# A change to a kernel

A Trainium2 kernel in raw Bass. Each change is traced through the code before it is run; then its result is given, and at the end why.

## The inputs

The reference program's inputs, by name, type and shape:

~~~text
L0_attn_a_x: float32 [4, 1024, 128]
L0_attn_a_w_qkv: float32 [384, 128]
L0_attn_a_w_fc: float32 [128, 128]
L0_attn_a_b_fc: float32 [128]
L0_attn_a_gamma: float32 [128]
L0_attn_a_beta: float32 [128]
L0_attn_b_Wq: float32 [128, 1024]
L0_attn_b_Wk: float32 [128, 512]
L0_attn_b_Wv: float32 [128, 512]
L0_attn_b_Wo: float32 [1024, 128]
L0_ffn_gate_w: float32 [128, 8]
L0_ffn_w1: float32 [8, 128, 512]
L0_ffn_w2: float32 [8, 512, 128]
~~~

## The kernel

This version passes the check below. Parts that the changes do not touch are left out, as marked.

~~~python
import concourse.bass as bass
from concourse import mybir
from contextlib import ExitStack
F32 = mybir.dt.float32
F16 = mybir.dt.float16
BF16 = mybir.dt.bfloat16
U32 = mybir.dt.uint32
ALU = mybir.AluOpType
ACT = mybir.ActivationFunctionType
AX_X = mybir.AxisListType.X
P = 128
B, S = 4, 1024
T = S // P
# ... lines 14 to 16 left out
E = 8
FC = 4
CAP = 2 * S // E
CH = CAP // P
ROWS = E * B
SCALE = float(P) ** -0.5
EPS = 1e-5
ONE = 8
WS = 64.0
class Steps:
    def __init__(self, sem):
        self.sem, self.base, self.n, self.outer = sem, ONE, 0, []
    @property
    def at(self):
        return self.base + self.n
    def step(self, instruction, n=1):
        instruction.then_inc(self.sem, n)
        self.n += n
        return self.at
    def expect(self, n=1):
        self.n += n
        return self.at
# ... lines 39 to 41 left out
    def leave(self, rounds):
        base, n, per = self.outer.pop()
        assert self.n == per, (self.sem, self.n)
        self.base, self.n = base, n + rounds * per
def flat(ap):
    return ap.rearrange("p a b -> p (a b)")
class Net:
# ... lines 49 to 51 left out
    def sb(self, ctx, name, shape, dt=F32):
        self.n += 1
        return ctx.enter_context(self.nc.sbuf_tensor(f"{name}_{self.n}", shape, dt))
    def ps(self, ctx, name, shape, dt=F32):
        self.n += 1
        return ctx.enter_context(self.nc.psum_tensor(f"{name}_{self.n}", shape, dt))
    def sem(self, ctx, name):
        self.n += 1
        return ctx.enter_context(self.nc.semaphore(f"{name}_{self.n}"))
    def makers(self, ctx):
        self.stage_sems = []
        def sem(name, swdge=False):
            if swdge:
                return self.sem(ctx, name)
            self.stage_sems.append(self.sem(ctx, name))
            return self.stage_sems[-1]
        return (lambda *a: self.sb(ctx, *a)), (lambda *a: self.ps(ctx, *a)), sem
    def raise_sems(self):
        with self.nc.Block() as block:
            @block.sync
            def _(sp):
                for s in self.stage_sems:
                    sp.sem_inc(s, ONE)
def load_stage(net, d):
# ... lines 76 to 85 left out
    with ExitStack() as tmp:
# ... lines 87 to 90 left out
        with nc.Block() as block:
            @block.sync
            def _(sp):
                for k in parts:
                    sp.dma_start(raw[k][:], d[k]).then_inc(s_raw[k], 16)
                x_tiles = d["x"].rearrange("(t p) c -> p t c", p=P)
                n = 0
                for b in range(B):
                    sp.dma_start(net.x[:, b * T:(b + 1) * T, :], x_tiles[:, b * T:(b + 1) * T, :]).then_inc(s_rest, 16)
                    n += 16
                for k in plain:
                    sp.dma_start(net.w[k][:], d[k]).then_inc(s_rest, 16)
                    n += 16
                sp.wait_ge(s_rest, n)
            @block.scalar
            def _(act):
                for k in parts:
                    act.wait_ge(s_raw[k], 16)
                    nc.scalar.activation(net.hi[k][:], raw[k][:], ACT.Copy, scale=WS).then_inc(s_hi, 1)
            @block.vector
            def _(dve):
                for i, k in enumerate(parts):
                    dve.wait_ge(s_raw[k], 16)
                    dve.wait_ge(s_hi, i + 1)
                    nc.vector.scalar_tensor_tensor(net.lo[k][:], raw[k][:], WS, net.hi[k][:], ALU.mult, ALU.subtract)
def norm_stats(nc, dve, done, sem_var, sem_std, stats, work, mean, rstd, src, n, loop):
    loop(n, lambda i, k: nc.vector.bn_stats(stats[:, bass.ds(i, 1), :].rearrange("p a b -> p (a b)"), src(i)))
    dve.wait_ge(done.sem, done.at)
# ... lines 119 to 123 left out
    dve.wait_ge(done.sem, done.at)
    done.step(nc.vector.tensor_scalar(mean, total, 0.5, None, op0=ALU.mult))
    done.step(nc.vector.tensor_tensor(sq, diff, diff, ALU.mult))
    dve.wait_ge(done.sem, done.at)
    done.step(nc.vector.tensor_scalar(sq, sq, 0.25, EPS, op0=ALU.mult, op1=ALU.add))
    dve.wait_ge(done.sem, done.at)
    sem_var.step(nc.vector.scalar_tensor_tensor(var, var, 1.0 / P, sq, ALU.mult, ALU.add))
    dve.wait_ge(sem_std.sem, sem_std.expect())
    done.step(nc.vector.reciprocal(rstd, var))
    dve.wait_ge(done.sem, done.at)
# ... lines 134 to 142 left out
def attention_a(net):
    nc, w = net.nc, net.w
    with ExitStack() as ctx:
        sb, ps, sem = net.makers(ctx)
# ... lines 147 to 161 left out
        psT = ps("psT", [P, S])
        psS = [ps(f"psS{i}", [P, S]) for i in range(2)]
        psC = ps("psC", [P, 512])
        s_var, s_std = sem("var"), sem("std")
        s_dve, s_pool = sem("dve"), sem("pool")
# ... lines 167 to 172 left out
        with nc.Block() as block:
            @block.tensor
            def _(pe):
                pe.matmul(psC[:, 0:P], w["wq_a"][:], w["wk_a"][:], start=True, stop=True).then_inc(s_g, 1)
                with pe.Fori(0, B) as b:
# ... lines 178 to 184 left out
                    pe.matmul(psC[:, P:P + 1], w["wv_aT"][:], xsum[:], start=True, stop=True).then_inc(s_v, 1)
                    pe.wait_ge(s_vb, ONE + b + 1)
                    pe.matmul(psC[:, 2 * P:3 * P], vsum_b[:], w["wfc_T"][:], start=True, stop=True).then_inc(s_c, 1)
                    pe.wait_ge(s_xhi, ONE + b + 1)
                    pe.wait_ge(s_xlo, ONE + b + 1)
                    for c in range(2):
                        cols = slice(c * 512, (c + 1) * 512)
                        for i, (l, r) in enumerate(((g_hi, xT_hi), (g_hi, xT_lo), (g_lo, xT_hi))):
                            last = pe.matmul(psT[:, cols], l[:], r[:, cols], start=(i == 0), stop=(i == 2))
# ... lines 194 to 196 left out
                    for t in range(T):
                        pe.wait_ge(s_exp, ONE + b * T + t - 1) if t >= 1 else pe.wait_ge(s_exp, ONE + b * T)
                        rows = slice(t * P, (t + 1) * P)
                        for c in range(2):
                            cols = slice(c * 512, (c + 1) * 512)
                            for i, (l, r) in enumerate(((qg_hi, xT_hi), (qg_hi, xT_lo), (qg_lo, xT_hi))):
                                last = pe.matmul(psS[t % 2][:, cols], l[:, rows], r[:, cols],
                                                 start=(i == 0), stop=(i == 2))
                        last.then_inc(s_s, 1)
            @block.vector
            def _(dve):
# ... lines 208 to 210 left out
                done.step(nc.vector.scalar_tensor_tensor(g_lo[:], psC[:, 0:P], WS, g_hi[:], ALU.mult, ALU.subtract))
                stats_of_x(net, dve, done, var, std, stats, work, mean[:], rstd[:])
                hvar, hstd = Steps(s_hvar), Steps(s_hstd)
                with dve.Fori(0, B) as b:
# ... lines 215 to 218 left out
                    for t in range(T):
                        i = b * T + t
                        nc.vector.tensor_scalar(xs[:, t, :], net.x[:, bass.ds(i, 1), :].rearrange("p a b -> p (a b)"),
                                                mean[:, bass.ds(i, 1)], rstd[:, bass.ds(i, 1)],
                                                op0=ALU.subtract, op1=ALU.mult).then_inc(s_xs, 1)
                    dve.wait_ge(s_xT, ONE + b + 1)
                    nc.vector.reduce_sum(xsum[:], psT[:], AX_X).then_inc(s_xsum, 1)
                    dve.wait_ge(s_xhi, ONE + b + 1)
                    dve.wait_ge(s_s, ONE + b * T)
                    nc.vector.tensor_tensor(xT_lo[:], psT[:], xT_hi[:], ALU.subtract).then_inc(s_xlo, 1)
                    dve.wait_ge(s_v, ONE + b + 1)
                    done.step(nc.vector.tensor_copy(vsum[:], psC[:, P:P + 1]))
                    dve.wait_ge(done.sem, done.at)
                    nc.vector.tensor_copy(vsum_b[:], vsum[:].to_broadcast([P, P])).then_inc(s_vb, 1)
                    dve.wait_ge(s_c, ONE + b + 1)
                    done.step(nc.vector.tensor_copy(crow[:], psC[:, 2 * P:3 * P]))
                    dve.wait_ge(s_qg, ONE + b + 1)
                    dve.wait_ge(s_qghi, ONE + b + 1)
                    nc.vector.tensor_tensor(qg_lo[:], psT[:], qg_hi[:], ALU.subtract).then_inc(s_qglo, 1)
                    for t in range(T):
                        dve.wait_ge(s_s, ONE + b * T + t + 1)
                        done.step(nc.vector.reduce_max(nmax[:, t:t + 1], psS[t % 2][:], AX_X, negate=True))
                        dve.wait_ge(done.sem, done.at)
                        nc.vector.tensor_scalar(nbias[:, t:t + 1], nmax[:, t:t + 1], SCALE / WS, None,
                                                op0=ALU.mult).then_inc(s_nb, 1)
                    dve.wait_ge(s_exp, ONE + (b + 1) * T)
                    done.step(nc.vector.reciprocal(rinv[:], rowsum[:]))
                    dve.wait_ge(done.sem, done.at)
                    done.step(nc.vector.tensor_tensor(wsum[:], rinv[:], rowsum[:], ALU.mult))
                    dve.wait_ge(done.sem, done.at)
                    for t in range(T):
                        done.step(nc.vector.scalar_tensor_tensor(h[:, t, :], crow[:], wsum[:, t:t + 1], xs[:, t, :],
                                                                 ALU.mult, ALU.add))
                    dve.wait_ge(done.sem, done.at)
                    done.step(nc.vector.tensor_tensor(h[:], h[:], w["bfc"][:, None, :].to_broadcast([P, T, P]), ALU.add))
                    dve.wait_ge(done.sem, done.at)
# ... lines 255 to 259 left out
                    dve.wait_ge(s_pool, ONE + 3 * b)
                    for t in range(T):
                        nc.vector.tensor_scalar(hn[:, t, :], h[:, t, :], hmean[:, t:t + 1], hrstd[:, t:t + 1],
                                                op0=ALU.subtract, op1=ALU.mult).then_inc(s_hn, 1)
                    for steps in (done, hvar, hstd):
                        steps.leave(B)
            @block.scalar
            def _(act):
                act.wait_ge(s_g, ONE + 1)
                nc.scalar.activation(g_hi[:], psC[:, 0:P], ACT.Copy, scale=WS).then_inc(s_ghi, 1)
                act.wait_ge(s_var, ONE + 1)
                nc.scalar.activation(work[:, 2, :], work[:, 2, :], ACT.Sqrt).then_inc(s_std, 1)
                with act.Fori(0, B) as b:
                    act.wait_ge(s_xsum, ONE + b + 1)
                    act.wait_ge(s_s, ONE + b * T)
                    nc.scalar.activation(xT_hi[:], psT[:], ACT.Copy).then_inc(s_xhi, 1)
                    act.wait_ge(s_qg, ONE + b + 1)
                    nc.scalar.activation(qg_hi[:], psT[:], ACT.Copy).then_inc(s_qghi, 1)
                    for t in range(T):
                        act.wait_ge(s_nb, ONE + b * T + t + 1)
                        if t >= 2:
                            act.wait_ge(s_exp, ONE + b * T + t - 1)
                        else:
                            act.wait_ge(s_exp, ONE + b * T)
                        nc.scalar.activation(prob[:, t % 2, :], psS[t % 2][:], ACT.Exp, bias=nbias[:, t:t + 1],
                                             scale=SCALE / WS, accum_out=rowsum[:, t:t + 1]).then_inc(s_exp, 1)
                    act.wait_ge(s_hvar, ONE + b + 1)
                    nc.scalar.activation(hwork[:, 2, :], hwork[:, 2, :], ACT.Sqrt).then_inc(s_hstd, 1)
            @block.gpsimd
            def _(pool):
                with pool.Fori(0, B) as b:
                    rows = net.x[:, bass.ds(b * T, T), :]
                    pool.wait_ge(s_hn, ONE + (b + 1) * T)
                    nc.gpsimd.tensor_tensor(hn[:], hn[:], w["gamma"][:, None, :].to_broadcast([P, T, P]), ALU.mult).then_inc(s_pool, 1)
                    pool.wait_ge(s_pool, ONE + b * 3 + 1)
                    nc.gpsimd.tensor_tensor(hn[:], hn[:], w["beta"][:, None, :].to_broadcast([P, T, P]), ALU.add).then_inc(s_pool, 1)
                    pool.wait_ge(s_pool, ONE + b * 3 + 2)
                    nc.gpsimd.tensor_tensor(rows, rows, hn[:], ALU.add).then_inc(s_pool, 1)
def ffn(net, xn_dram, out=None):
    with ExitStack() as ctx:
        idx = net.sb(ctx, "idx", [P, CH, ROWS], U32)
        token = net.sb(ctx, "token", [P, CH, ROWS])
        weight = net.sb(ctx, "weight", [P, CH, ROWS])
        ffn_route(net, xn_dram, idx, token, weight)
        ffn_experts(net, xn_dram, idx, token, weight, out)
def ffn_route(net, xn_dram, idx, token, weight):
    nc, w = net.nc, net.w
# ... lines 307 to 312 stand in the diff
        sb, ps, sem = net.makers(ctx)
        stats, work = sb("stats", [P, NT, 6]), sb("work", [P, 4, NT])
        mean, rstd = sb("mean", [P, NT]), sb("rstd", [P, NT])
        xs = [sb(f"xs{i}", [P, T, P]) for i in range(2)]
        xT = [sb(f"xT{i}", [P, S]) for i in range(2)]
# ... lines 318 to 340 stand in the diff
        with nc.Block() as block:
            @block.sync
            def _(sp):
                for b in range(B):
                    sp.wait_ge(s_xs, ONE + (b + 1) * T)
                    sp.dma_start(xn_tiles[:, b * T:(b + 1) * T, :], xs[b % 2][:]).then_inc(s_xn[b % 2], 16)
                for i in range(2):
                    sp.wait_ge(s_xn[i], ONE + 16 * B // 2)
            @block.tensor
            def _(pe):
                for b in range(B):
                    pe.wait_ge(s_xs, ONE + (b + 1) * T)
                    if b >= 2:
                        pe.wait_ge(s_xTs, ONE + b - 1)
                    for t in range(T):
                        last = pe.transpose(psT[b % 2][:, t * P:(t + 1) * P], xs[b % 2][:, t, :], w["ident"][:])
                    last.then_inc(s_xT, 1)
                    pe.wait_ge(s_xTs, ONE + b + 1)
                    if b:
                        pe.wait_ge(s_lgs, ONE + b)
                    for t in range(T):
                        last = pe.matmul(psL[:, t * E:(t + 1) * E], xT[b % 2][:, t * P:(t + 1) * P], w["gate"][:],
                                         start=True, stop=True)
                    last.then_inc(s_lg, 1)
                def count(mask):
                    for t in range(T):
                        last = pe.matmul(psC[:, 0:ROWS], w["ones"][:], mask[:, t, :], start=(t == 0), stop=(t == T - 1))
                    last.then_inc(s_count, 1)
                def rank(mask):
                    for t in range(T):
                        for i in range(t + 1):
# ... lines 372 to 394 stand in the diff
                nc.scalar.activation(work[:, 2, :], work[:, 2, :], ACT.Sqrt).then_inc(s_std, 1)
                for b in range(B):
                    act.wait_ge(s_xT, ONE + b + 1)
                    if b >= 2:
                        act.wait_ge(s_lg, ONE + b - 1)
                    nc.scalar.activation(xT[b % 2][:], psT[b % 2][:], ACT.Copy).then_inc(s_xTs, 1)
                act.wait_ge(s_sub, ONE + 1)
                nc.scalar.activation(prob[:], prob[:], ACT.Exp).then_inc(s_exp, 1)
            @block.vector
            def _(dve):
                done, var, std, mask, used = Steps(s_dve), Steps(s_var), Steps(s_std), Steps(s_mask), Steps(s_used)
                counts = Steps(s_count)
                def settle():
                    dve.wait_ge(done.sem, done.at)
                stats_of_x(net, dve, done, var, std, stats, work, mean[:], rstd[:])
                for b in range(B):
                    if b >= 2:
                        dve.wait_ge(s_xT, ONE + b - 1)
                        dve.wait_ge(s_xn[b % 2], ONE + 16 * (b // 2))
                    for t in range(T):
                        i = b * T + t
                        nc.vector.tensor_scalar(xs[b % 2][:, t, :], net.x[:, i, :], mean[:, i:i + 1], rstd[:, i:i + 1],
                                                op0=ALU.subtract, op1=ALU.mult).then_inc(s_xs, 1)
                for b in range(B):
                    dve.wait_ge(s_lg, ONE + b + 1)
                    nc.vector.tensor_copy(logits[:, b * T:(b + 1) * T, :].rearrange("p t e -> p (t e)"),
                                          psL[:, 0:T * E]).then_inc(s_lgs, 1)
                dve.wait_ge(s_lgs, ONE + B)
                done.step(nc.vector.reduce_max(top[:], logits[:], AX_X))
# ... lines 424 to 430 stand in the diff
                settle()
                done.step(nc.vector.reciprocal(tot[:], tot[:]))
                settle()
                for b in range(B):
                    rows = slice(b * T, (b + 1) * T)
# ... lines 436 to 472 stand in the diff
                                                         ALU.is_ge, ALU.mult))
# ... lines 474 to 488 stand in the diff
                dve.wait_ge(s_rank, ONE + 1)
                ranks = psR[:, 0:T * ROWS].rearrange("p (t r) -> p t r", t=T)
                done.step(nc.vector.tensor_tensor(slot[:], ranks, over_tiles(room), ALU.is_le))
                settle()
                done.step(nc.vector.tensor_tensor(equal[:], slot[:], equal[:], ALU.mult))
                settle()
                mask.step(nc.vector.tensor_tensor(taken[:], above[:], equal[:], ALU.add))
                dve.wait_ge(s_mask, mask.at)
                dve.wait_ge(s_rank, ONE + 2)
                done.step(nc.vector.tensor_tensor(slot[:], ranks, taken[:], ALU.mult))
# ... lines 499 to 520 stand in the diff
    LOOK = 2
    XB = 4
    UNITS = B * E
    with ExitStack() as ctx:
        sb, ps, sem = net.makers(ctx)
        xg = [sb(f"xg{i}", [P, CH, P]) for i in range(XB)]
        xg_hi, xg_lo = ([sb(f"xg_{n}{i}", [P, CAP], F16) for i in range(2)] for n in ("hi", "lo"))
        hid = [sb(f"hid{i}", [P, FC * CAP]) for i in range(2)]
        hid_hi, hid_lo = ([sb(f"hid_{n}{i}", [P, FC, CAP], F16) for i in range(2)] for n in ("hi", "lo"))
        y_hi, y_lo = ([sb(f"y_{n}{i}", [P, CH, P], F16) for i in range(2)] for n in ("hi", "lo"))
        place = [sb(f"place{i}", [P, CH, S], F16) for i in range(2)]
        rounded = sb("rounded", [P, S], BF16)
        psX = ps("psX", [P, 512])
        psH = [ps(f"psH{i}", [P, FC * CAP]) for i in range(2)]
        psY = ps("psY", [P, 512])
        psA = ps("psA", [P, S])
# ... lines 537 to 543 left out
        with nc.Block() as block:
            @block.gpsimd
            def _(pool):
                for n in range(UNITS + LOOK):
                    if n >= XB:
                        pool.wait_ge(s_xT, ONE + n - XB + 1)
                    r = n % UNITS
                    for c in range(CH):
                        pool.indirect_dma_start(xg[n % XB][:, c, :], None, xn_dram,
                                                bass.IndirectOffsetOnAxis(ap=idx[:, c, r:r + 1], axis=0)
                                                ).then_inc(s_xg[n % XB], 16)
            @block.tensor
            def _(pe):
                def turn(b, u):
                    pe.wait_ge(s_xg[u % XB], 16 * CH * (b * (E // XB) + u // XB + 1))
                    pe.wait_ge(s_xlo, ONE + b * E + u)
                    for c in range(CH):
                        last = pe.transpose(psX[:, c * P:(c + 1) * P], xg[u % XB][:, c, :], w["ident"][:])
                    last.then_inc(s_xT, 1)
                def up(b, u):
                    pe.wait_ge(s_xlo, ONE + b * E + u + 1)
                    pe.wait_ge(s_gelu, ONE + b * E + u - 1)
                    for f in range(FC):
                        col = (u % E * FC + f) * P
                        for i, (l, r) in enumerate(((net.hi, xg_hi), (net.hi, xg_lo), (net.lo, xg_hi))):
                            last = pe.matmul(psH[u % 2][:, f * CAP:(f + 1) * CAP], l["w1"][:, col:col + P], r[u % 2][:],
                                             start=(i == 0), stop=(i == 2))
                    last.then_inc(s_h, 1)
                def down(b, u):
                    pe.wait_ge(s_hlo, ONE + b * E + u + 1)
                    pe.wait_ge(s_ylo, ONE + b * E + u)
                    for c in range(CH):
# ... lines 576 to 582 left out
                def back(b, u):
# ... lines 584 to 587 left out
                    for t in range(T):
                        for c in range(CH):
                            for i, r in enumerate((y_hi, y_lo)):
                                last = pe.matmul(psA[:, t * P:(t + 1) * P], place[u % 2][:, c, t * P:(t + 1) * P],
                                                 r[u % 2][:, c, :], start=(u == 0 and t % 4 == 0 and c == 0 and i == 0),
                                                 stop=(u == E - 1 and c == CH - 1 and i == 1), skip_group_check=True)
                    last.then_inc(s_back, 1)
                for u in range(LOOK):
                    turn(0, u)
                    up(0, u)
                with pe.Fori(0, B) as b:
                    for u in range(E):
                        turn(b, u + LOOK)
                        down(b, u)
                        up(b, u + LOOK)
                        back(b, u)
            @block.scalar
            def _(act):
                def cast(b, u):
                    act.wait_ge(s_xT, ONE + b * E + u + 1)
                    act.wait_ge(s_h, ONE + b * E + u - 1)
                    nc.scalar.activation(xg_hi[u % 2][:], psX[:, 0:CAP], ACT.Copy).then_inc(s_xhi, 1)
                def gelu(b, u):
                    act.wait_ge(s_h, ONE + b * E + u + 1)
                    act.wait_ge(s_hlo, ONE + b * E + u - 1)
                    nc.scalar.activation(hid[u % 2][:], psH[u % 2][:], ACT.Gelu_apprx_tanh,
                                         scale=1.0 / WS).then_inc(s_gelu, 1)
                def weigh(b, u):
                    act.wait_ge(s_y, ONE + b * E + u + 1)
                    act.wait_ge(s_back, ONE + b * E + u - 1)
                    for c in range(CH):
                        nc.scalar.activation(y_hi[u % 2][:, c, :], psY[:, c * P:(c + 1) * P], ACT.Copy,
                                             scale=weight[:, c, bass.ds(b * E + u, 1)]).then_inc(s_yhi, 1)
                for u in range(LOOK):
                    cast(0, u)
                    gelu(0, u)
                with act.Fori(0, B) as b:
                    for u in range(E):
                        cast(b, u + LOOK)
                        weigh(b, u)
                        gelu(b, u + LOOK)
            @block.vector
            def _(dve):
                def low(b, u):
                    dve.wait_ge(s_xhi, ONE + b * E + u + 1)
                    nc.vector.tensor_tensor(xg_lo[u % 2][:], psX[:, 0:CAP], xg_hi[u % 2][:], ALU.subtract).then_inc(s_xlo, 1)
                def split(b, u):
# ... lines 635 to 638 left out
                    nc.vector.tensor_tensor(hid_lo[u % 2][:].rearrange("p f s -> p (f s)"), hid[u % 2][:],
                                            hid_hi[u % 2][:].rearrange("p f s -> p (f s)"), ALU.subtract).then_inc(s_hlo, 1)
# ... lines 641 to 643 left out
                        last = nc.vector.tensor_scalar(place[u % 2][:, c, :], w["iota"][:], token[:, c, bass.ds(b * E + u, 1)],
                                                       None, op0=ALU.is_equal)
                    last.then_inc(s_place, 1)
                def weigh_low(b, u):
                    dve.wait_ge(s_yhi, ONE + CH * (b * E + u + 1))
# ... lines 649 to 656 left out
                with dve.Fori(0, B) as b:
# ... lines 658 to 665 left out
                    rows = net.x[:, bass.ds(b * T, T), :]
                    nc.vector.tensor_tensor(rows, rows, rounded[:].rearrange("p (t c) -> p t c", t=T),
                                            ALU.add).then_inc(s_added, 1)
            @block.sync
            def _(sp):
                if out is not None:
                    out_tiles = out.rearrange("(t p) c -> p t c", p=P)
                    for b in range(B):
                        sp.wait_ge(s_added, ONE + b + 1)
                        sp.dma_start(out_tiles[:, b * T:(b + 1) * T, :], net.x[:, b * T:(b + 1) * T, :]).then_inc(s_out, 16)
                    sp.wait_ge(s_out, ONE + 16 * B)
def attention_b(net):
# ... lines 678 to 691 left out
    with ExitStack() as ctx:
        sb, ps, sem = net.makers(ctx)
# ... lines 694 to 706 left out
        psT = ps("psT", [P, S])
# ... lines 708 to 721 left out
        def until(eng, s, b, per, n):
            if isinstance(b, int) and b * per + n <= 0:
                return
            eng.wait_ge(s, ONE + b * per + n)
        def pe_scores(pe, b, a, z):
            g, q, j = unit(a, z)
            r, width, k = j % 2, (q + 1) * P, slot_of(a)
            bank, rows = score_bank(k, z), slice(q * P, (q + 1) * P)
# ... lines 730 to 740 left out
        def pe_proj(pe, b, k, n):
# ... lines 742 to 745 left out
            if i < GROUP + 1:
                key, col = ("wk", j * P) if i == 0 else ("wq", (j * GROUP + i - 1) * P)
                for c in range(2):
                    cols = bass.ds(seq * S + c * 512, 512)
# ... lines 750 to 774 left out
        def pe_turn(pe, b, a, z):
            g, q, j = unit(a, z)
            until(pe, s_p[z], b, NP, a + 1)
            for c in range(0, q + 1, 4):
                n = CHUNKS * a + (2 if z else c // 4)
                until(pe, s_Ts, b, CHUNKS * NP, n - 1)
                for i in range(c, min(q + 1, c + 4)):
                    at = n % 2 * 512 + (i - c) * P
# ... lines 783 to 797 left out
        def dve_xT_low(dve, b):
            dve.wait_ge(s_xhi, ONE + b + 1)
            nc.vector.tensor_tensor(xT_lo[:, b * S:(b + 1) * S], psT[:], xT_hi[:, b * S:(b + 1) * S],
                                    ALU.subtract).then_inc(s_xlo, 1)
        def dve_rope(dve, b, k, n):
# ... lines 803 to 807 left out
            nc.vector.tensor_tensor(by_cos[m % 2][:], src[:], w["cos"][:], ALU.mult).then_inc(s_rope, 1)
            for lo, hi in ((0, HALF), (HALF, 0)):
                nc.vector.tensor_tensor(by_sin[m % 2][lo:lo + HALF, :], src[hi:hi + HALF, :], w["sin"][hi:hi + HALF, :],
                                        ALU.mult).then_inc(s_rope, 1)
        def dve_max(dve, b, a, z, done):
# ... lines 813 to 816 left out
            dve.wait_ge(done.sem, done.at)
            nc.vector.tensor_scalar(nbias[:, z, a % NP:a % NP + 1], nmax[:, z, a % NP:a % NP + 1], SCALE / (WS * WS), None,
                                    op0=ALU.mult).then_inc(s_nb[z], 1)
        def dve_divide(dve, b, a, z, done):
# ... lines 821 to 823 left out
            dve.wait_ge(done.sem, done.at)
            p = prob[z][a % 2][:, 0:(q + 1) * P]
            nc.vector.tensor_scalar(p, p, rinv[:, z, a % NP:a % NP + 1], 1.0 / WS, op0=ALU.mult, op1=ALU.mult).then_inc(s_p[z], 1)
# ... lines 827 to 866 left out
        with nc.Block() as block:
            @block.tensor
            def _(pe):
# ... lines 870 to 901 left out
            def _(dve):
# ... lines 903 to 907 left out
                for b in range(B):
                    if b >= 2:
                        dve.wait_ge(s_xT, ONE + b - 1)
                    for t in range(T):
                        i = b * T + t
                        nc.vector.tensor_scalar(xs_of(b)[:, t * P:(t + 1) * P], net.x[:, i, :], mean[:, i:i + 1],
                                                rstd[:, i:i + 1], op0=ALU.subtract, op1=ALU.mult).then_inc(s_xs, 1)
# ... lines 915 to 921 left out
                with dve.Fori(0, B) as b:
# ... lines 923 to 933 left out
                    for c in range(2):
                        until(dve, s_y, b, 2, c + 1)
                        rows = net.x[:, bass.ds(b * T + c * 4, 4), :]
                        nc.vector.tensor_tensor(rows, psT[:, c * 512:(c + 1) * 512].rearrange("p (t c) -> p t c", t=4), rows,
                                                ALU.add).then_inc(s_ys, 1)
            @block.gpsimd
            def _(pool):
                R = GROUP + 1
                def rotate(n, i, r):
                    m = (r * R + i) % 2
                    cos, sin, hi, lo = by_cos[m], by_sin[m], qk_hi[r][i], qk_lo[r][i]
                    if i == 0 and not isinstance(n, int):
                        pool.wait_ge(s_s[0], ONE + n * PAIRS - PAIRS)
                        pool.wait_ge(s_s[1], ONE + n * PAIRS - PAIRS)
                    pool.wait_ge(s_rope, ONE + 3 * (n * R + i + 1))
                    nc.gpsimd.tensor_tensor(hi[:], cos[:], sin[:], ALU.add).then_inc(s_rsum, 1)
                    nc.gpsimd.tensor_tensor(cos[:], cos[:], sin[:], ALU.add).then_inc(s_rsum, 1)
                    pool.wait_ge(s_rsum, ONE + 2 * (n * R + i + 1))
                    nc.gpsimd.tensor_tensor(lo[:], cos[:], hi[:], ALU.subtract).then_inc(s_rot, 1)
                for i in range(R):
                    rotate(0, i, 0)
                with pool.Fori(0, B * NKV // 2) as h:
                    for r in range(2):
                        for i in range(R):
                            rotate(2 * h + r + 1, i, 1 - r)
            @block.scalar
            def _(act):
                act.wait_ge(s_var, ONE + 1)
                nc.scalar.activation(work[:, 2, :], work[:, 2, :], ACT.Sqrt).then_inc(s_std, 1)
                for b in range(B):
                    act.wait_ge(s_xT, ONE + b + 1)
                    nc.scalar.activation(xT_hi[:, b * S:(b + 1) * S], psT[:], ACT.Copy).then_inc(s_xhi, 1)
                for k in range(-PROJ, LOOK):
                    act_take(act, 0, k)
                act_exp(act, 0, 0, 1)
                with act.Fori(0, B) as b:
                    for k in range(STEPS):
                        kind, a = SLOTS[k]
                        if kind == "pair":
                            act_probT(act, b, a, 0)
                            act_exp(act, b, a + 1, 1)
                            act_probT(act, b, a, 1)
                        act_take(act, b, k + LOOK)
                        if kind == "pair":
                            act_oT(act, b, a)
# ... lines 979 to 1028 left out
~~~

## The check

Each version is built for the chip and then run in the instruction-level simulator with its race detector on. The run must end, and the outputs must be finite and agree with the reference within bounds. A version can fail by a data race, a semaphore race, a deadlock, NaN or inf, wrong values, a read of memory that it has not written, or a refusal by the build. The simulator fills memory that was never written with NaN and refuses most reads of bytes that still belong to an earlier tile.

## Change 1, to the kernel above

~~~diff
--- before.py
+++ after.py
@@ -307,6 +307,12 @@
     PARTS = 3
     UP = 2.0 ** 15
     COLS = 1 + PARTS
+    FINE = 32
+    COARSE = CAP // FINE
+    QUARTERS = P // FINE
+    GROUPS = ROWS // QUARTERS
+    BITS = 11
+    ROUND = 1.5 * 2.0 ** 23
     LEAST = 2.0 ** -126
     MANTISSA = 23
     with ExitStack() as ctx:
@@ -318,23 +324,36 @@
         logits, prob = sb("logits", [P, NT, E]), sb("prob", [P, NT, E])
         pairs = sb("pairs", [P, T, ROWS])
         top, tot = sb("top", [P, NT]), sb("tot", [P, NT])
-        reach, trial, step, passed = (sb(n, [P, ROWS]) for n in ("reach", "trial", "step", "passed"))
+        trial, higher, lower, step, passed = (sb(n, [P, ROWS]) for n in ("trial", "higher", "lower", "step", "passed"))
         above, equal, taken = (sb(n, [P, T, ROWS], F16) for n in ("above", "equal", "taken"))
         room, slot, part = sb("room", [P, ROWS]), sb("slot", [P, T, ROWS]), sb("part", [P, T, ROWS])
-        cols = sb("cols", [P, T, ROWS, COLS], F16)
-        to_slot = [sb(f"to_slot{i}", [P, T, CAP], F16) for i in range(2)]
+        whole = sb("whole", [P, T, ROWS])
+        coarse, fine = sb("coarse", [P, T, ROWS], F16), sb("fine", [P, T, ROWS], F16)
+        cols = sb("cols", [P, B, T * E, COLS], F16)
+        is_coarse, is_fine = sb("is_coarse", [P, B, T * E, COARSE], F16), sb("is_fine", [P, B, T * E, FINE], F16)
+        moved = sb("moved", [P, B, T * E, COLS, COARSE], F16)
+        summed = sb("summed", [P, GROUPS, QUARTERS, COARSE])
         psT = [ps(f"psT{i}", [P, S]) for i in range(2)]
         psL = ps("psL", [P, 512])
         psC = ps("psC", [P, 512])
         psR = ps("psR", [P, 512])
-        psI = ps("psI", [P, 512])
+        lists = psT[0][:].rearrange("p (g q k c) -> p g q k c", g=GROUPS, q=QUARTERS, k=COLS)
         s_var, s_std, s_dve = sem("var"), sem("std"), sem("dve")
         s_xs, s_xT, s_xTs, s_lg, s_lgs = sem("xs"), sem("xT"), sem("xT_sb"), sem("logits"), sem("logits_sb")
         s_xn = [sem(f"xn_dram{i}") for i in range(2)]
         s_sub, s_exp, s_mask, s_count, s_used = sem("sub"), sem("exp"), sem("mask"), sem("count"), sem("count_used")
-        s_rank, s_slots, s_listed = sem("rank"), sem("to_slot"), sem("listed")
+        s_rank, s_fine, s_moved, s_listed = sem("rank"), sem("is_fine"), sem("moved"), sem("listed")
+        s_numbers = sem("numbers_moved")
+        s_coarse, s_cols, s_pairs, s_pool = sem("is_coarse"), sem("cols"), sem("pairs"), sem("pool")
         xn_tiles = xn_dram.rearrange("(t p) c -> p t c", p=P)
         COUNTS = 7 + MANTISSA + 2
+        def by_sequence(te):
+            return te.rearrange("p b (t e) -> p t b e", t=T)
+        def rows_of(tr):
+            return tr.rearrange("p t (b e) -> p t b e", b=B)
+        def move(engine, b, k):
+            return engine.tensor_tensor(moved[:, b, :, k, :], is_coarse[:, b],
+                                        cols[:, b, :, k][:, :, None].to_broadcast([P, T * E, COARSE]), ALU.mult)
         def over_tiles(rows):
             return rows[:][:, None, :].to_broadcast([P, T, ROWS])
         net.raise_sems()
@@ -372,23 +391,45 @@
                             last = pe.matmul(psR[:, t * ROWS:(t + 1) * ROWS], w["upto" if i == t else "ones"][:],
                                              mask[:, i, :], start=(i == 0), stop=(i == t))
                     last.then_inc(s_rank, 1)
-                with pe.Fori(0, COUNTS) as n:
-                    pe.wait_ge(s_mask, ONE + n + 1)
-                    count(above)
+                with pe.Fori(0, COUNTS // 4) as n:
+                    for i in range(4):
+                        pe.wait_ge(s_mask, ONE + 4 * n + i + 1)
+                        count(above)
                 pe.wait_ge(s_mask, ONE + COUNTS + 1)
                 rank(equal)
                 pe.wait_ge(s_mask, ONE + COUNTS + 2)
                 rank(taken)
-                with pe.Fori(0, ROWS // 2) as h:
-                    for i in range(2):
-                        pe.wait_ge(s_slots, ONE + (2 * h + i + 1) * T)
-                        for c in range(CH):
-                            for t in range(T):
-                                last = pe.matmul(psI[:, bass.ds(((2 * h + i) * CH + c) * COLS, COLS)],
-                                                 to_slot[i][:, t, c * P:(c + 1) * P],
-                                                 cols[:, t, bass.ds(2 * h + i, 1), :].rearrange("p a k -> p (a k)"),
-                                                 start=(t == 0), stop=(t == T - 1))
-                        last.then_inc(s_listed, 1)
+                with pe.Fori(0, B) as b:
+                    pe.wait_ge(s_fine, ONE + b + 1)
+                    pe.wait_ge(s_numbers, ONE + b + 1)
+                    pe.wait_ge(s_moved, ONE + PARTS * (b + 1))
+                    for g in range(E // QUARTERS):
+                        for t in range(T):
+                            rows = slice(t * E + g * QUARTERS, t * E + (g + 1) * QUARTERS)
+                            group = bass.ds(b * (E // QUARTERS) + g, 1)
+                            last = pe.matmul(lists[:, group].rearrange("p a q k c -> p (a q k c)"),
+                                             is_fine[:, bass.ds(b, 1), rows, :].rearrange("p a r f -> p (a r f)"),
+                                             moved[:, bass.ds(b, 1), rows].rearrange("p a r k c -> p (a r k c)"),
+                                             start=(t == 0), stop=(t == T - 1))
+                    last.then_inc(s_listed, 1)
+            @block.gpsimd
+            def _(pool):
+                pool.wait_ge(s_pairs, ONE + 1)
+                nc.gpsimd.tensor_copy(by_sequence(cols[:, :, :, 0]), w["number"][:][:, :, None, None].to_broadcast([P, T, B, E])
+                                      ).then_inc(s_cols, 1)
+                nc.gpsimd.tensor_scalar(part[:], pairs[:], UP, None, op0=ALU.mult).then_inc(s_pool, 1)
+                for k in range(PARTS):
+                    pool.wait_ge(s_pool, ONE + 1 + k)
+                    nc.gpsimd.tensor_copy(by_sequence(cols[:, :, :, 1 + k]), rows_of(part[:])).then_inc(s_cols, 1)
+                    if k < PARTS - 1:
+                        pool.wait_ge(s_cols, ONE + 2 + k)
+                        nc.gpsimd.tensor_tensor(rows_of(part[:]), rows_of(part[:]), by_sequence(cols[:, :, :, 1 + k]),
+                                                ALU.subtract).then_inc(s_pool, 1)
+                pool.wait_ge(s_cols, ONE + COLS)
+                for b in range(B):
+                    pool.wait_ge(s_coarse, ONE + b + 1)
+                    for k in range(1, COLS):
+                        move(nc.gpsimd, b, k).then_inc(s_moved, 1)
             @block.scalar
             def _(act):
                 act.wait_ge(s_var, ONE + 1)
@@ -424,7 +465,6 @@
                 settle()
                 nc.vector.tensor_tensor(prob[:], logits[:], top[:][:, :, None].to_broadcast([P, NT, E]),
                                         ALU.subtract).then_inc(s_sub, 1)
-                done.step(nc.vector.memset(reach[:], LEAST))
                 done.step(nc.vector.memset(trial[:], LEAST * 2.0 ** 64))
                 dve.wait_ge(s_exp, ONE + 1)
                 done.step(nc.vector.reduce_sum(tot[:], prob[:], AX_X))
@@ -436,37 +476,44 @@
                     done.step(nc.vector.tensor_tensor(pairs[:, :, b * E:(b + 1) * E], prob[:, rows, :],
                                                       tot[:, rows][:, :, None].to_broadcast([P, T, E]), ALU.mult))
                 settle()
-                def probe():
+                dve.sem_inc(s_pairs, 1)
+                def probe(up):
                     mask.step(nc.vector.tensor_tensor(above[:], pairs[:], over_tiles(trial), ALU.is_ge))
+                    up()
+                    settle()
                     dve.wait_ge(s_count, counts.expect())
-                    done.step(nc.vector.scalar_tensor_tensor(passed[:], psC[:, 0:ROWS], float(CAP), trial[:],
+                    done.step(nc.vector.scalar_tensor_tensor(passed[:], psC[:, 0:ROWS], float(CAP), higher[:],
                                                              ALU.is_ge, ALU.mult))
                     settle()
-                    done.step(nc.vector.tensor_tensor(reach[:], reach[:], passed[:], ALU.max))
+                    done.step(nc.vector.tensor_tensor(trial[:], lower[:], passed[:], ALU.max))
                     settle()
                 for k in reversed(range(7)):
-                    probe()
-                    if k:
-                        done.step(nc.vector.tensor_scalar(trial[:], reach[:], 2.0 ** 2 ** (k - 1), None, op0=ALU.mult))
-                        settle()
-                done.step(nc.vector.tensor_scalar(step[:], reach[:], 0.5, None, op0=ALU.mult))
-                done.step(nc.vector.tensor_scalar(trial[:], reach[:], 1.5, None, op0=ALU.mult))
-                settle()
-                with dve.Fori(0, MANTISSA) as n:
-                    for c, per in ((done, 4), (mask, 1), (counts, 1)):
+                    def exponent():
+                        up, down = (2.0 ** 2 ** (k - 1), 2.0 ** -2 ** (k - 1)) if k else (1.0, 0.5)
+                        done.step(nc.vector.tensor_scalar(higher[:], trial[:], up, None, op0=ALU.mult))
+                        done.step(nc.vector.tensor_scalar(lower[:], trial[:], down, None, op0=ALU.mult))
+                    probe(exponent)
+                def mantissa():
+                    done.step(nc.vector.tensor_scalar(step[:], step[:], 0.5, None, op0=ALU.mult))
+                    settle()
+                    done.step(nc.vector.tensor_tensor(higher[:], trial[:], step[:], ALU.add))
+                    done.step(nc.vector.tensor_tensor(lower[:], trial[:], step[:], ALU.subtract))
+                def last_bit():
+                    done.step(nc.vector.tensor_copy(higher[:], trial[:]))
+                    done.step(nc.vector.tensor_tensor(lower[:], trial[:], step[:], ALU.subtract))
+                done.step(nc.vector.tensor_scalar(step[:], trial[:], 0.5, None, op0=ALU.mult))
+                done.step(nc.vector.tensor_scalar(trial[:], trial[:], 1.5, None, op0=ALU.mult))
+                settle()
+                rounds = (MANTISSA - 1) // BITS
+                with dve.Fori(0, rounds) as n:
+                    for c, per in ((done, 5 * BITS), (mask, BITS), (counts, BITS)):
                         c.enter(n, per)
-                    mask.step(nc.vector.tensor_tensor(above[:], pairs[:], over_tiles(trial), ALU.is_ge))
-                    done.step(nc.vector.tensor_scalar(step[:], step[:], 0.5, None, op0=ALU.mult))
-                    dve.wait_ge(s_count, counts.expect())
-                    done.step(nc.vector.scalar_tensor_tensor(passed[:], psC[:, 0:ROWS], float(CAP), trial[:],
-                                                             ALU.is_ge, ALU.mult))
-                    settle()
-                    done.step(nc.vector.tensor_tensor(reach[:], reach[:], passed[:], ALU.max))
-                    settle()
-                    done.step(nc.vector.tensor_tensor(trial[:], reach[:], step[:], ALU.add))
-                    settle()
+                    for i in range(BITS):
+                        probe(mantissa)
                     for c in (done, mask, counts):
-                        c.leave(MANTISSA)
+                        c.leave(rounds)
+                probe(last_bit)
+                reach = trial
                 mask.step(nc.vector.tensor_tensor(above[:], pairs[:], over_tiles(reach), ALU.is_ge))
                 dve.wait_ge(s_count, counts.expect())
                 done.step(nc.vector.scalar_tensor_tensor(reach[:], psC[:, 0:ROWS], float(CAP), reach[:],
@@ -474,15 +521,6 @@
                 settle()
                 mask.step(nc.vector.tensor_tensor(above[:], pairs[:], over_tiles(reach), ALU.is_gt))
                 mask.step(nc.vector.tensor_tensor(equal[:], pairs[:], over_tiles(reach), ALU.is_equal))
-                done.step(nc.vector.tensor_copy(cols[:, :, :, 0], w["number"][:][:, :, None].to_broadcast([P, T, ROWS])))
-                done.step(nc.vector.tensor_scalar(part[:], pairs[:], UP, None, op0=ALU.mult))
-                settle()
-                for k in range(PARTS):
-                    done.step(nc.vector.tensor_copy(cols[:, :, :, 1 + k], part[:]))
-                    settle()
-                    if k < PARTS - 1:
-                        done.step(nc.vector.tensor_tensor(part[:], part[:], cols[:, :, :, 1 + k], ALU.subtract))
-                        settle()
                 dve.wait_ge(s_count, counts.expect())
                 done.step(nc.vector.tensor_scalar(room[:], psC[:, 0:ROWS], -1.0, float(CAP), op0=ALU.mult, op1=ALU.add))
                 settle()
@@ -499,22 +537,47 @@
                 settle()
                 done.step(nc.vector.tensor_scalar(slot[:], slot[:], -1.0, None, op0=ALU.add))
                 settle()
-                with dve.Fori(0, ROWS // 2) as h:
-                    for i in range(2):
-                        dve.wait_ge(s_listed, ONE + 2 * h + i - 1)
-                        for t in range(T):
-                            nc.vector.tensor_scalar(to_slot[i][:, t, :], w["iota"][:, 0:CAP], slot[:, t, bass.ds(2 * h + i, 1)],
-                                                    None, op0=ALU.is_equal).then_inc(s_slots, 1)
-                dve.wait_ge(s_listed, ONE + ROWS)
-                lists = psI[:, 0:ROWS * CH * COLS].rearrange("p (r c k) -> p c r k", r=ROWS, c=CH)
-                done.step(nc.vector.tensor_copy(token[:], lists[:, :, :, 0]))
-                done.step(nc.vector.tensor_copy(weight[:], lists[:, :, :, PARTS]))
+                done.step(nc.vector.tensor_scalar(whole[:], slot[:], 1.0 / FINE, -0.5 + 0.5 / FINE, op0=ALU.mult, op1=ALU.add))
+                settle()
+                done.step(nc.vector.tensor_scalar(whole[:], whole[:], ROUND, None, op0=ALU.add))
+                settle()
+                done.step(nc.vector.tensor_scalar(whole[:], whole[:], -ROUND, None, op0=ALU.add))
+                settle()
+                done.step(nc.vector.tensor_copy(coarse[:], whole[:]))
+                done.step(nc.vector.scalar_tensor_tensor(fine[:], whole[:], -float(FINE), slot[:], ALU.mult, ALU.add))
+                settle()
+                def where(out, part, b):
+                    n = out.shape[3]
+                    return nc.vector.tensor_tensor(out[:, b].rearrange("p (t e) n -> p t e n", t=T),
+                                                   w["iota"][:, 0:n][:, None, None, :].to_broadcast([P, T, E, n]),
+                                                   part[:, :, b * E:(b + 1) * E][:, :, :, None].to_broadcast([P, T, E, n]),
+                                                   ALU.is_equal)
+                dve.wait_ge(s_cols, ONE + 1)
+                where(is_coarse, coarse, 0).then_inc(s_coarse, 1)
+                for b in range(B):
+                    where(is_fine, fine, b).then_inc(s_fine, 1)
+                    if b + 1 < B:
+                        where(is_coarse, coarse, b + 1).then_inc(s_coarse, 1)
+                    dve.wait_ge(s_coarse, ONE + b + 1)
+                    move(nc.vector, b, 0).then_inc(s_numbers, 1)
+                dve.wait_ge(s_listed, ONE + B)
+                done.step(nc.vector.tensor_copy(summed[:], lists[:, :, :, PARTS, :]))
+                for k in reversed(range(1, PARTS)):
+                    settle()
+                    done.step(nc.vector.tensor_tensor(summed[:], summed[:], lists[:, :, :, k, :], ALU.add))
+                settle()
+                for i in range(QUARTERS):
+                    own = slice(i * FINE, (i + 1) * FINE)
+                    for q in range(QUARTERS):
+                        part_of = slice(q * FINE, (q + 1) * FINE)
+                        for c in range(CH):
+                            rows = slice(i, ROWS, QUARTERS)
+                            at = c * QUARTERS + q
+                            done.step(nc.vector.tensor_copy(token[part_of, c, rows], lists[own, :, i, 0, at]))
+                            done.step(nc.vector.tensor_scalar(weight[part_of, c, rows], summed[own, :, i, at],
+                                                              1.0 / (UP * WS), None, op0=ALU.mult))
                 settle()
                 done.step(nc.vector.tensor_tensor(flat(idx[:]), flat(token[:]), w["rowbase"][:], ALU.add))
-                for k in reversed(range(1, PARTS)):
-                    done.step(nc.vector.tensor_tensor(weight[:], weight[:], lists[:, :, :, k], ALU.add))
-                    settle()
-                done.step(nc.vector.tensor_scalar(weight[:], weight[:], 1.0 / (UP * WS), None, op0=ALU.mult))
                 settle()
 def ffn_experts(net, xn_dram, idx, token, weight, out):
     nc, w = net.nc, net.w
~~~

### Trace

1. Hunks in order.
 - Constants: FINE=32, CAP=2*1024/8=256, COARSE=8, QUARTERS=4, GROUPS=8, BITS=11, ROUND=1.5*2^23.
 - Buffers: `reach` and `to_slot` go. `higher`, `lower`, `whole`, `coarse`, `fine`, `is_coarse`, `is_fine`, `moved` and `summed` come. `cols` is reshaped, and `psI` gives way to `lists`, a view of `psT[0]`.
 - Semaphores: `s_slots` goes; `s_fine`, `s_moved`, `s_numbers`, `s_coarse`, `s_cols`, `s_pairs` and `s_pool` come.
 - PE: the count loop runs four counts per trip, and the list matmuls run per sequence.
 - Pool: new block that builds `cols` and multiplies `moved`.
 - DVE: the search is rewritten, the `cols` code is removed, slots are split into coarse and fine, and the lists are unpacked by quadrant.

2. Counts. PE runs COUNTS=7+23+2=32 counts, as COUNTS//4=8 trips of 4. The first trip waits ONE+1..ONE+4, the last ONE+29..ONE+32. DVE mask steps: 7 exponent probes, rounds=(23-1)//11=2 trips of 11, one `probe(last_bit)`, then is_ge and is_gt. That is 7+22+1+2=32. `equal` is the 33rd and `taken` the 34th, matching the `COUNTS + 1` and `COUNTS + 2` waits.

3. Does `leave` hold its assertion? `probe(mantissa)` has three done steps in `mantissa`, then `passed` and `trial`, so 5 each and 55 per trip against `5 * BITS`. Mask and counts give 11 each. The body of `enter` is left out, but the removed code called it in this form.

4. Exponent search. `trial` starts at 2^-126*2^64. At k=6, up is 2^32 and `2.0 ** -2 ** 5` parses as 2^-32, so the exponent offset goes to 96 or 32. At k=1 the moves are +1 or -1; at k=0 the trial stays or halves. The smallest offset is 1 before the last probe and 0 after it, which equals the old floor LEAST. `max(lower, passed)` chooses `higher` when passed and `lower` when `passed` is 0.

5. Mantissa search. With base R, step=0.5R and trial=1.5R. A probe halves step, then moves the trial by plus or minus it. After 22 probes step is 2^-23 R, and the last probe keeps trial or subtracts 2^-23 R. Every value fits 24 bits, so the result is the largest passing threshold, as before.

6. Search hazards. The next mask step overwrites `above` only after `dve.wait_ge(s_count, counts.expect())`, so PE has read it. PE overwrites `psC` only after that next mask step, which comes after the settle covering the read of `psC`. `trial` is read by the mask step outside `done`, but the s_count wait covers that read before `trial` is rewritten.

7. One unwaited pair: `step = 0.5*trial`, then `trial = 1.5*trial` in place. Does the second damage the first's input? This is write-after-read on VectorE. The Trainium skill's vector page, "The DRAIN you can't avoid", says the next op does not start until the pipe empties, and its stale-data warning concerns read-after-write. Both read the settled `trial`. The write comes behind the first op's reads.

8. Pool start. `dve.sem_inc(s_pairs, 1)` is a sequencer instruction, so it signals nothing about engine completion by itself. Just before it, `settle()` waits for every `pairs` write through `done`. The increment therefore follows landed data.

9. Pool counts. The number copy gives s_cols 1 and the scaling gives s_pool 1. k=0 waits s_pool 1 and copies (s_cols 2), waits 2 and subtracts (s_pool 2). k=1 waits 2, copies (3), waits 3, subtracts (3). k=2 waits 3 and copies (4). The final wait is ONE+4. All s_cols increments come from one engine in its queue order, and DVE waits ONE+1 for column 0. `part` is now touched only by Pool in the printed lines. All operands are SBUF, so the ban on Pool access to PSUM is met.

10. Coarse and fine. Slot -1 gives -1/32-0.5+1/64=-0.515625, rounded to -1, so coarse=-1 matches no iota and fine=31 is multiplied by zero rows. Slot 0 gives -0.484 to 0, slot 31 gives 0.484 to 0, slot 32 gives 0.516 to 1, slot 255 gives 7.484 to 7 with fine 31. ROUND has unit spacing, and its addition and removal are separate fp32 writes with settles between. F16 holds all results exactly.

11. `where` and `move`. b=0: is_coarse[0] (s_coarse 1), is_fine[0] (s_fine 1), is_coarse[1] (2), wait 1, number multiply (s_numbers 1). b=2: is_fine[2] (3), is_coarse[3] (4), wait 3. b=3: is_fine[3] only, wait 4. Pool waits ONE+b+1 and writes k=1,2,3; DVE writes k=0. These bytes interleave (16-byte runs in a 64-byte pitch) but never overlap. PE waits s_fine b+1, s_numbers b+1 and s_moved 3(b+1), so every byte of its operands is written. The patterns have at most three free dims beside the partition.

12. Matmul shapes. Stationary is 4 rows*32=128 columns, moving is 4*4*8=128 columns, both contiguous. Group 2b+g covers rows b*8+4g onward. Eight groups of 128 fp32 fill exactly 1024 columns; group 3 ends at 511 and group 4 starts the second bank, so none crosses. Does a later `start` spoil an earlier group? The PSUM page says it clears bits of the bank, not data. Each group finishes all eight t before the next begins.

13. Reuse of `psT[0]`. ACT last reads it for b=2, and PE waits `s_xTs` up to ONE+4 before its logits. DVE reads `lists` only after `s_listed` reaches ONE+B, set by each sequence's last matmul. No bank sharing remains open.

14. Unpacking. Diagonal block i sits on partitions 32i..32i+31. `at=c*4+q` is slot at*32+f = c*128+q*32+f, landing at partition 32q+f of chunk c. Rows i, i+4, ..., i+28 meet groups 0..7. For i=3, q=3, c=1: at=7, rows 3..31, partitions 96..127. Each op has one tensor input, so the two-SBUF-input quadrant hazard does not arise. The `summed` adds take one PSUM input each, parts 3, 2, 1 as before. All (i,q,c) combinations write all of `token` and `weight`, with a settle before `idx`.

15. Space. Added: 128+1024+1024+4096+16384+16384+1024 bytes less 8192, about 31 KiB per partition. The printed route buffers then come to roughly 70 KiB. The resident weights are left out, so a full total cannot be formed, though 208 KiB is far off. PSUM drops from eight banks to seven.

16. Weighing. No fault was found. The riskiest new access is PE reading `moved`, written by two engines; it is closed by `pe.wait_ge(s_moved, ONE + PARTS * (b + 1))` with the s_numbers wait. Residual doubt lies in how strictly the check treats the interleaved writes and the write-after-read of step 7. The forecast is a pass.

Verdict before the run: it passes the check (chance of passing: 82 in 100).

### Result

The version passed the check.

## Why change 1 passed

A near version failed with a semaphore race:

~~~text
SemaphoreRace: PE (I-10714) waits for semaphore $147 moved_154 >= 12, which can be met by DVE (I-1870) (incremented it to 9), Pool (I-1284) (incremented it to 10), Pool (I-1285) (incremented it to 11), Pool (I-1286) (incremented it to 12) and also by Pool (I-1284) (incremented it to 10), Pool (I-1285) (incremented it to 11), Pool (I-1286) (incremented it to 12), Pool (I-1288) (incremented it to 14), Pool (I-1289) (incremented it to 15), Pool (I-1290) (incremented it to 16): on hardware the wait may pass after either.
~~~

From that version to this one:

~~~diff
--- before.py
+++ after.py
@@ -344,4 +344,5 @@
         s_sub, s_exp, s_mask, s_count, s_used = sem("sub"), sem("exp"), sem("mask"), sem("count"), sem("count_used")
         s_rank, s_fine, s_moved, s_listed = sem("rank"), sem("is_fine"), sem("moved"), sem("listed")
+        s_numbers = sem("numbers_moved")
         s_coarse, s_cols, s_pairs, s_pool = sem("is_coarse"), sem("cols"), sem("pairs"), sem("pool")
         xn_tiles = xn_dram.rearrange("(t p) c -> p t c", p=P)
@@ -401,5 +402,6 @@
                 with pe.Fori(0, B) as b:
                     pe.wait_ge(s_fine, ONE + b + 1)
-                    pe.wait_ge(s_moved, ONE + COLS * (b + 1))
+                    pe.wait_ge(s_numbers, ONE + b + 1)
+                    pe.wait_ge(s_moved, ONE + PARTS * (b + 1))
                     for g in range(E // QUARTERS):
                         for t in range(T):
@@ -558,5 +560,5 @@
                         where(is_coarse, coarse, b + 1).then_inc(s_coarse, 1)
                     dve.wait_ge(s_coarse, ONE + b + 1)
-                    move(nc.vector, b, 0).then_inc(s_moved, 1)
+                    move(nc.vector, b, 0).then_inc(s_numbers, 1)
                 dve.wait_ge(s_listed, ONE + B)
                 done.step(nc.vector.tensor_copy(summed[:], lists[:, :, :, PARTS, :]))
~~~

The place that could most easily have broken is `moved`: DVE writes column 0 and Pool columns 1 to 3, and PE reads all four. DVE issues `where(is_coarse, coarse, b + 1)` before `move(nc.vector, b, 0)`, so Pool may start sequence b+1 while DVE's product for b is pending.

The near version counted both engines on `s_moved` and waited for `ONE + COLS * (b + 1)`, which is 8 + 4 = 12 at b=0. The message gives one set that meets it: DVE 9, then Pool 10, 11, 12. The other holds six Pool increments and none of DVE's, and four of those six suffice: three of b=0 and one of b=1. PE could then read column 0 of `moved` before DVE wrote it. That stale read on a chip is possible, but not run.

Now `pe.wait_ge(s_numbers, ONE + b + 1)` counts DVE alone, and `pe.wait_ge(s_moved, ONE + PARTS * (b + 1))` counts Pool alone: 9 and 11 at b=0, 12 and 20 at b=3. The k-th increment of each semaphore is always the same instruction. The deciding rule comes from the message: a wait must not be meetable by an increment that it did not count and that is ordered neither after the wait nor after the increments that it counted. The skill pages state a DMA counterpart, two DMAs in flight sharing one semaphore.

The trace in hindsight. The forecast was right. Step 11 decided it: it runs the b=0, 2 and 3 orders and gives PE's three waits, with DVE writing k=0 and Pool k=1 to 3. Step 16 names `moved` as the riskiest access and quotes the wait that closes it. Neither says that one shared semaphore would let Pool's b+1 products stand in for DVE's; step 9 makes the single-engine point only for `s_cols`.

Step 7 takes only part of its page: the section it names adds that a next op that is not held starts earlier, and by the page's model this second op, on the same start quadrant, need not be held. The drain alone therefore does not order the pair. The recount gives 32 counts, 55 done steps per trip, 1024 columns and about 31 KiB added.

Steps 3 and 15 touched left-out parts and said so. The pass shows that the checker accepts the interleaved writes and step 7's in-place `trial`; it settles neither for a chip.

To carry over. When a change splits one buffer's writes between two engines, check for each consumer wait whether one engine can run ahead and supply the other's increments. A separate semaphore per engine, each with its own count, closes that here.
